# A change to a kernel

A Trainium2 kernel in Tile. Each change is traced through the code before it is run; then its result is given, and at the end why.

## The inputs

From the reference program:

~~~python
kernel_name = 'mk_decoder_preln_d2_seqx_r8_1c85c8'
~~~

The reference program's inputs, by name, type and shape:

~~~text
x: float32 [16, 128, 256]
ctx_2048: float32 [16, 128, 256]
mask_1xSxS2_ff0: float32 [1, 128, 128]
L0_attn_W_Q: float32 [16, 256, 128]
L0_attn_W_K: float32 [16, 256, 128]
L0_attn_W_V: float32 [16, 256, 128]
L0_attn_W_O: float32 [16, 128, 256]
L0_attn_b_Q: float32 [16, 128]
L0_attn_b_K: float32 [16, 128]
L0_attn_b_V: float32 [16, 128]
L0_attn_b_O: float32 [256]
L0_xattn_time_decay: float32 [256]
L0_xattn_time_first: float32 [256]
L0_ffn_router_w: float32 [16, 256]
L0_ffn_w_gate: float32 [16, 256, 176]
L0_ffn_w_up: float32 [16, 256, 176]
L0_ffn_w_down: float32 [16, 176, 256]
L0_ffn_sh_gate: float32 [256, 704]
L0_ffn_sh_up: float32 [256, 704]
L0_ffn_sh_down: float32 [704, 256]
L0_ffn_sh_gate_w: float32 [256, 1]
L1_attn_g_q: float32 [256]
L1_attn_Wq: float32 [256, 256]
L1_attn_bq: float32 [256]
L1_attn_g_kv: float32 [256]
L1_attn_Wkv: float32 [256, 512]
L1_attn_bkv: float32 [512]
L1_attn_g_head: float32 [16]
L1_attn_Wo: float32 [256, 256]
L1_attn_bo: float32 [256]
L1_xattn_Wq: float32 [256, 2048]
L1_xattn_bq: float32 [2048]
L1_xattn_Wk: float32 [256, 512]
L1_xattn_bk: float32 [512]
L1_xattn_Wv: float32 [256, 512]
L1_xattn_bv: float32 [512]
L1_xattn_Wo: float32 [2048, 256]
L1_xattn_qn_w: float32 [128]
L1_xattn_kn_w: float32 [128]
L1_ffn_w_gate: float32 [832, 256]
L1_ffn_w_up: float32 [832, 256]
L1_ffn_w_down: float32 [256, 832]
~~~

## The kernel

This version passes the check below. Parts that the changes do not touch are left out, as marked.

~~~python
import math
from contextlib import ExitStack
import concourse.bass as bass
import concourse.tile as tile
from concourse import mybir
from concourse.masks import make_identity
from concourse._compat import with_exitstack
F32 = mybir.dt.float32
BF16 = mybir.dt.bfloat16
I32 = mybir.dt.int32
AF = mybir.ActivationFunctionType
ALU = mybir.AluOpType
AX = mybir.AxisListType
PSUM = bass.MemoryType.PSUM
P = 128
B = 16
S = 128
D = 256
NK = D // P
G = 4
NG = B // G
GT = G * S
H = 16
DH = 128
HD1 = 16
NKV = 4
E = 16
TOPK = 4
IMOE = 176
CAP = B * S
ROWS = E * CAP
NTILES = B * TOPK + E - 1
ISH = 704
SHJ = (ISH + P - 1) // P
IFF = 832
FFJ = (IFF + P - 1) // P
LN_EPS = 1e-5
ATT_EPS = 1.1920928955078125e-07
RMS_EPS = 1e-6
Q_EPS = 1e-5
IGNORE = -100000.0
NEG = -1e38
MAGIC = 12582912.0
RSQ = 1.0 / math.sqrt(DH)
@with_exitstack
def decoder(ctx, tc, a, out):
    nc = tc.nc
    V, A, PE, GP = nc.vector, nc.scalar, nc.tensor, nc.gpsimd
    const = ctx.enter_context(tc.tile_pool(name="const", bufs=1))
    pools, accstack = {}, ExitStack()
    ctx.enter_context(accstack)
    def openacc():
        pools["acc"] = accstack.enter_context(tc.tile_pool(name="acc", bufs=1, space=PSUM, reuse_waits="tile"))
    openacc()
    def ps4(name, pool="main"):
        return pools[pool].tile([P, 4, P], F32, tag="ps", name=name)
    def ps1(name, pool="main"):
        return pools[pool].tile([P, 512], F32, tag="ps", name=name)
    def vector_load(name, shape, pool=const, eng=nc.scalar):
        t = pool.tile(list(shape), F32, tag=name, name=name)
        eng.dma_start(t, a[name])
        return t
    xg = [const.tile([P, G, D], F32, tag=f"x{g}", name=f"x{g}") for g in range(NG)]
    xt = [xg[b // G][:, b % G, :] for b in range(B)]
    def load_x(g, ts=(0, G)):
        lo, hi = ts
        nc.sync.dma_start(xg[g][:, lo:hi], a["x"][g * G + lo : g * G + hi].rearrange("t s d -> s t d"))
# ... lines 68 to 70 left out
    w0 = w0stack.enter_context(tc.tile_pool(name="w0", bufs=1, reuse_waits="tile"))
    wq = w0.tile([P, NK, H, DH], F32, name="wq")
    wk = w0.tile([P, NK, H, DH], F32, name="wk")
    wv = w0.tile([P, NK, H, DH], F32, name="wv")
    wo = w0.tile([P, H, D], F32, name="wo")
# ... lines 76 to 80 left out
        hs = slice(4 * r, 4 * r + 4)
# ... lines 82 to 87 left out
    ident = const.tile([P, P], F32, name="ident")
    make_identity(nc, ident)
    ident_b = const.tile([P, P], BF16, name="ident_b")
    GP.tensor_copy(ident_b, ident)
    ones = const.tile([P, P], F32, name="ones")
    V.memset(ones, 1.0)
    zeros_b = const.tile([1, 2 * D], BF16, name="zeros_b")
    V.memset(zeros_b, 0.0)
    mhalf = const.tile([P, 2 * H], F32, name="mhalf")
    GP.memset(mhalf, -0.5)
    ET, SPE = mybir.EngineType.PE, mybir.EngineType.SP
    tdecay = vector_load("L0_xattn_time_decay", [P, NK])
    tfirst = vector_load("L0_xattn_time_first", [P, NK])
    def power(v, n):
        power.last = GP.tensor_tensor(v, v, mhalf[:, :n], ALU.pow).ins
    def norm_stats(pool, g, n=G):
        st = pool.tile([P, G, 6], F32, tag="bnst", name="bnst")
        mv = pool.tile([P, G, 2], F32, tag="bnmv", name="bnmv")
        r = pool.tile([P, G], F32, tag="rstd", name="rstd")
        for t in range(G):
            V.bn_stats(st[:, t, :], xt[g * G + t])
            V.bn_aggr(mv[:, t, :], st[:, t, :])
            if (t + 1) % n == 0:
                ts = slice(t + 1 - n, t + 1)
                V.tensor_scalar_add(r[:, ts], mv[:, ts, 1], LN_EPS)
                power(r[:, ts], n)
        return mv, r
    def norm_rows(pool, g, mv, scale):
        hs = []
        for t in range(G):
            h = pool.tile([P, D], F32, tag="hrow", name="hrow", bufs=G)
            V.tensor_scalar(h, xt[g * G + t], mv[:, t, 0:1], scale[:, t : t + 1], ALU.subtract, ALU.mult)
            hs.append(h)
        return hs
    def norm_T(hs, dst, psum):
        pts = [ps4("lnT", psum) for _ in range(NK)]
        for t in range(G):
            for k in range(NK):
                PE.transpose(pts[k][:, t, :], hs[t][:, k * P : (k + 1) * P], ident)
        for k in range(NK):
            nc.any.tensor_copy(dst(k), pts[k])
    def by_tiles(hT, k):
        return hT[:, k, :].rearrange("p (t s) -> p t s", t=G)
    def rows_accumulator(name):
        acc = pools["acc"].tile([P, G, D], F32, tag="acc", name=name)
        for j in range(2):
            PE.matmul(
                acc[:, 2 * j : 2 * j + 2, :].rearrange("p t d -> p (t d)"), zeros_b[:, :P], zeros_b,
                start=True, stop=False, skip_group_check=True,
            )
        return acc
    def heads_out(acc, t, zT, w, h0, last):
        for i in range(4):
            ins = PE.matmul(
                acc[:, t, :], zT[:, i, :], w[:, h0 + i, :], start=False, stop=last and i == 3,
                skip_group_check=True,
            )
        return ins.ins
    def last_dim(v, n):
        return v.unsqueeze(len(v.shape)).to_broadcast(list(v.shape) + [n])
    def softmax(pool, sc, p):
        nmax = pool.tile([P, 4], F32, tag="nmax", name="nmax", bufs=3)
        softmax.last = V.tensor_reduce(nmax, sc, AX.X, ALU.max, negate=True).ins
        rs = pool.tile([P, 4], F32, tag="rsum", name="rsum", bufs=4)
        for i in range(4):
            A.activation(p[:, i, :], sc[:, i, :], AF.Exp, bias=nmax[:, i : i + 1], accum_out=rs[:, i : i + 1])
        return rs
    def normalised(p, rs):
        V.reciprocal(rs, rs)
        V.tensor_tensor(p, p, last_dim(rs, S), ALU.mult)
    def heads_T(pool, p):
        pt = ps4("pT")
        for i in range(4):
            PE.transpose(pt[:, i, :], p[:, i, :], ident)
        pT = pool.tile([P, 4, S], F32, tag="probT", name="probT", bufs=2)
        nc.any.tensor_copy(pT, pt)
        return pT
    def pipeline(n, stages):
        for step in range(n + max(lag for _, lag in stages)):
            for f, lag in stages:
                if 0 <= step - lag < n:
                    f(step - lag)
    NQ = H // 4
    def place(u):
        return u // (NQ * G), u // G % NQ, u % G
    SP = S + 1
    rt = ctx.enter_context(tc.tile_pool(name="rt", bufs=1, side="right", reuse_waits="tile"))
    wkvstack = ExitStack()
    wkp = wkvstack.enter_context(tc.tile_pool(name="wkv", bufs=1, side="right", reuse_waits="tile"))
    def flat(v):
        return v.rearrange("p t s -> p (t s)")
    wpad = []
    def wkv_setup():
        wneg = wkp.tile([P, NK], F32, name="wneg")
        A.activation(wneg, tdecay, AF.Exp)
        V.tensor_scalar_mul(wneg, wneg, -1.0)
        for k in range(NK):
            w = wkp.tile([P, G, SP], F32, tag=f"wpad{k}", name=f"wpad{k}")
            GP.tensor_copy(w, last_dim(wneg[:, k : k + 1], SP).to_broadcast([P, G, SP]))
            GP.memset(w[:, :, 0:1], NEG)
            wpad.append(w)
        return wneg
    behind = []
    UNIT, SMALL = 15, 3
    def take(steps, credit, unit=UNIT):
        credit += unit
        while steps and credit > 0:
            cost = next(steps[0], None)
            if cost is None:
                steps.pop(0)
            else:
                credit -= cost
        return min(credit, 0)
    def wkv(g, psum):
# ... lines 202 to 206 left out
        kp = [wkp.tile([P, G, SP], F32, tag=f"kp{k}", name=f"kp{k}") for k in range(NK)]
        yield 3
        hs = norm_rows(wkp, g, mv, rstd)
# ... lines 210 to 213 left out
        for k in range(NK):
            def padded(tag, first):
                r = wkp.tile([P, G, SP], F32, tag=tag, name=tag)
                if first is not None:
                    GP.memset(r[:, :, 0:1], first)
                return r, r[:, :, :S], r[:, :, 1:]
            def plain(tag):
                return wkp.tile([P, G, S], F32, tag=tag, name=tag)
# ... lines 222 to 271 left out
    dram = ctx.enter_context(tc.tile_pool(name="dram", bufs=1, space=bass.MemoryType.DRAM))
    hs = dram.tile([ROWS, D], F32, name="hs")
    idx = rt.tile([P, B, TOPK], I32, name="idx")
    wts = rt.tile([P, B, TOPK], F32, name="wts")
    sg = rt.tile([P, B], F32, name="sg")
    upto = rt.tile([P, B + 1, E], F32, name="upto")
    routed_T = {}
    rc = {}
    scatters = []
    def some_scatters(n, after=None):
        for f, t, k in scatters[:n]:
            with tc.issue_after(after) if after else ExitStack():
                f(t, k)
        del scatters[:n]
    def route_setup():
        rw = wkp.tile([P, NK, E + 1], F32, name="rw")
        nc.scalar.dma_start(rw, a["L0_ffn_router"].rearrange("(k p) e -> p k e", p=P))
        notfirst = wkp.tile([P, G, E], F32, name="notfirst")
        GP.memset(notfirst, 1.0)
        GP.memset(notfirst[:, :, 0:1], 0.0)
        before = wkp.tile([P, P], BF16, name="before")
# ... lines 293 to 296 left out
        ones_b = wkp.tile([P, P], BF16, name="ones_b")
        GP.memset(ones_b, 1.0)
        kth = wkp.tile([P, TOPK], F32, name="kth")
        for k in range(TOPK):
            GP.memset(kth[:, k : k + 1], float(k + 1))
        first = wkp.tile([P, E], F32, name="first")
# ... lines 303 to 305 left out
        pid = rt.tile([P, 1], F32, name="pid")
        GP.iota(pid, pattern=[[0, 1]], base=0, channel_multiplier=1, allow_small_or_imprecise_dtypes=True)
        jrow = rt.tile([P, P], F32, name="jrow")
        GP.iota(jrow, pattern=[[1, P]], base=0, channel_multiplier=0, allow_small_or_imprecise_dtypes=True)
        vals = rt.tile([P, 2, 2], F32, name="vals")
        start_ = rt.tile([P, 1], F32, name="start")
# ... lines 312 to 316 left out
        onehot = rt.tile([P, 2, E], F32, name="onehot")
        tie = rt.tile([P, 2], F32, name="tie")
# ... lines 319 to 323 left out
        zero = wkp.tile([P, 2 * D], F32, name="zero")
# ... lines 325 to 330 left out
    def route(g, psum):
# ... lines 332 to 334 left out
        def small(tag, shape, dt=F32):
            return wkp.tile(list(shape), dt, tag=tag, name=tag)
        tiles = slice(g * G, (g + 1) * G)
        mv, rstd = norm_stats(wkp, g)
        hg = rt.tile([P, G, D], F32, tag="hg", name="hg")
# ... lines 340 to 343 left out
        hT = rt.tile([P, NK, GT], F32, tag=f"hT{g}", name=f"hT{g}")
# ... lines 345 to 348 left out
        plg = pools[psum].tile([P, G, 32], F32, tag="ps", name="plg")
# ... lines 350 to 384 left out
        def count(src):
            V.tensor_tensor_scan(
                rank.rearrange("p t e -> p (t e)"), rc["notfirst"].rearrange("p t e -> p (t e)"),
                src.rearrange("p t e -> p (t e)"), 0.0, ALU.mult, ALU.add,
            )
# ... lines 390 to 407 left out
        pc = pools[psum].tile([P, 2, G, E], F32, tag="ps", name="pcnt")
# ... lines 409 to 424 left out
        def over_k(v):
            return v.unsqueeze(2).to_broadcast([P, G, TOPK, E])
# ... lines 427 to 436 left out
        def scatter(t, k):
            b = g * G + t
            ins = GP.indirect_dma_start(
                hs[:, :], bass.IndirectOffsetOnAxis(ap=idx[:, b, k : k + 1], axis=0), hg[:, t, :], None,
            ).ins
            tc.declare_no_dep(ins, group="hs", reason="no two tokens of an expert have one place")
            tc.add_to_no_dep_group("hs", ins)
# ... lines 444 to 447 left out
    def wkv_and_route(g, psum):
        yield from wkv(g, psum)
        yield from route(g, psum)
    psum0 = ExitStack()
    for name, n in (("main", 4), ("side", 2)):
        pools[name] = psum0.enter_context(tc.tile_pool(name=f"ps_{name}", bufs=n, space=PSUM, reuse_waits="tile"))
    with tc.tile_pool(name="l0", bufs=2, reuse_waits="tile") as wk0:
        hTs, qTs, kTs, live, accs, norms = {}, {}, {}, {}, {}, {}
        side, last_pool, credit = [], [], [0]
        bo_row = wk0.tile([P, D], F32, name="bo_row", bufs=1)
        def bias_rows():
            pb = ps1("pbo", "side")
            for k in range(NK):
                PE.transpose(pb[:, k * P : (k + 1) * P], bO[:, k : k + 1].to_broadcast([P, P]), ident)
            V.tensor_copy(bo_row, pb[:, :D])
        def norm0(g, part):
            if part == 0:
                norms[g] = norm_stats(wk0, g, G if g else G // 2)
            elif part == 1:
                norms[g] = norm_rows(wk0, g, *norms[g])
            else:
                hTs[g] = wk0.tile([P, NK, GT], F32, tag="hT", name="hT")
                norm_T(norms.pop(g), lambda k: by_tiles(hTs[g], k), "side")
        def add_bias(g):
            GP.tensor_tensor(xg[g], xg[g], bo_row.unsqueeze(1).to_broadcast([P, G, D]), ALU.add)
        def project(g, hq, i):
            h = 4 * hq + i
            for w, bias, dst, tag in ((wq, bQ, qTs, "qT"), (wk, bK, kTs, "kT")):
                pj = ps1("proj")
                for k in range(NK):
                    PE.matmul(pj, w[:, k, h, :], hTs[g][:, k, :], start=k == 0, stop=k == NK - 1)
                r = wk0.tile([P, GT], F32, tag=tag, name=tag, bufs=8)
                A.activation(r, pj, AF.Identity, bias=bias[:, h : h + 1])
                dst[g, hq, i] = r
        def scores(u):
# ... lines 483 to 487 left out
            sc = wk0.tile([P, 4, S], F32, tag="sc", name="sc", bufs=3)
# ... lines 489 to 499 left out
            v = wk0.tile([P, 4, DH], F32, tag="v", name="v", bufs=4)
# ... lines 501 to 503 left out
        def ahead(u):
            g, hq, t = place(u)
            if hq == NQ - 2 and t < 3 and g + 1 < NG:
                with tc.issue_after(softmax.last):
                    norm0(g + 1, t)
            if hq == 0 and t == 2:
                add_bias(g)
            if (u // G + 1) < NG * NQ:
                project(*place(u + G)[:2], t)
        def turn(u):
            p, v = live[u]
            live[u] = heads_T(wk0, p), v
        def values(u):
            g, hq, t = place(u)
            pT, v = live.pop(u)
            pz = ps4("z")
            for i in range(4):
                PE.matmul(pz[:, i, :], v[:, i, :], pT[:, i, :], start=True, stop=True)
            zT = wk0.tile([P, 4, S], F32, tag="zT", name="zT", bufs=2)
            V.tensor_tensor(zT, pz, last_dim(bV[:, 4 * hq : 4 * hq + 4], S), ALU.add)
            live[u] = zT
        def project_out(u):
            g, hq, t = place(u)
            if u + 4 >= NG * NQ * G:
                between(u + 4)
            if hq == 0 and t == 0:
                accs[g] = rows_accumulator("acc_l0")
            behind[:] = [heads_out(accs[g], t, live.pop(u), wo, 4 * hq, hq == NQ - 1)]
            if hq == NQ - 1 and t % 2 == 1:
                x = xg[g][:, t - 1 : t + 1, :]
                V.tensor_tensor(x, x, accs[g][:, t - 1 : t + 1, :], ALU.add)
                if t == G - 1:
                    side.append(wkv_and_route(g, "side" if g + 1 < NG else "main"))
        def between(u):
            some_scatters(2 if u < NG * NQ * G - 4 else 4, last_pool[0])
            with tc.issue_after(softmax.last):
                credit[0] = take(side, credit[0], 18)
# ... lines 541 to 545 left out
        with tc.manual_schedule(engines={ET}):
# ... lines 547 to 556 left out
    tps = psum1.enter_context(tc.tile_pool(name="tps", bufs=4, space=PSUM, reuse_waits="tile"))
    for name, n, bufs in (("acc", "acc1", 1), ("main", "ps1", 2)):
        pools[name] = psum2.enter_context(
            tc.tile_pool(name=n, bufs=bufs, space=PSUM, side="right", reuse_waits="tile")
        )
    qp = ctx.enter_context(tc.tile_pool(name="ternary", bufs=1, reuse_waits="tile"))
    moestack = ExitStack()
    shstack = ExitStack()
    big = ctx.enter_context(tc.tile_pool(name="big", bufs=1, reuse_waits="tile"))
    wbig = big.tile([P, NK * E * 2 * IMOE], F32, name="wbig")
    wgu = wbig.rearrange("p (k e i) -> p k e i", k=NK, e=E)
    mp = moestack.enter_context(tc.tile_pool(name="moe", bufs=3, reuse_waits="tile"))
    shp = shstack.enter_context(tc.tile_pool(name="shared", bufs=1, reuse_waits="tile"))
    wsh = shp.tile([P, 2 * NK * ISH + SHJ * D], F32, name="wsh")
# ... lines 571 to 585 left out
    HM = IMOE // 2
    wd = mp.tile([HM, E, 2, D], F32, name="wd", bufs=1)
    for j in range(2):
        nc.sync.dma_start(wd[:, :, j, :], a["L0_ffn_w_down"][:, j * HM : (j + 1) * HM, :].rearrange("e p d -> p e d"))
    acts, saccs, last_pe = {}, {}, []
    def sh_hidden(u):
# ... lines 592 to 594 left out
        pg, pu = tps.tile([P, GT], F32, tag="t", name="pg"), tps.tile([P, GT], F32, tag="t", name="pu")
# ... lines 596 to 603 left out
        s = shp.tile([P, GT], F32, tag="silu", name="silu", bufs=2)
        A.activation(s[:, :n], pg[:, :n], AF.Silu)
        act = shp.tile([P, GT], F32, tag="act", name="act", bufs=3)
        sh_hidden.last = V.tensor_tensor(act[:, :n], s[:, :n], pu[:, :n], ALU.mult).ins
        acts[u] = act
    def sh_down(u):
        g, j = divmod(u, SHJ)
        if j == 0:
            saccs[g] = rows_accumulator("acc_sh")
        acc, act = saccs[g], acts.pop(u)
        for t in range(G) if j < nfull else (0, 2, 1, 3):
            r, at = (slice(0, P), t) if j < nfull else (slice(t // 2 * HP, (t // 2 + 1) * HP), t % 2)
            ins = PE.matmul(
                acc[:, t, :], act[r, at * S : (at + 1) * S], wsd[r, j, :], start=False, stop=j == SHJ - 1,
                skip_group_check=True,
            )
        sh_down.last = ins.ins
        if j == SHJ - 1:
            for t in range(G):
                b = g * G + t
                V.scalar_tensor_tensor(xt[b], acc[:, t, :], sg[:, b : b + 1], xt[b], ALU.mult, ALU.add)
    why = "the map holds each of its candidates once"
    NB = 8
    held, where, live = {}, {}, {}
    def fetch(j):
        row = nc.values_load(
            tmapT[0:1, 1, j : j + 1], engines=[SPE], min_val=0, max_val=ROWS - P, skip_runtime_bounds_check_because=why,
        )
        where[j] = row
        hx = mp.tile([P, D], F32, tag="hx", name="hx", bufs=4)
        ins = nc.sync.dma_start(hx, hs[bass.ds(row, P), :]).ins
        tc.declare_no_dep(ins, group="stores", reason="each tile has rows of its own")
        tc.add_to_no_dep_group("fetches", ins)
        live[j] = hx
    tmapT = rt.tile([1, 2, P], I32, name="tmapT")
    def tile_map():
        per = rt.tile([P, 2, B], F32, name="per")
        for h in range(2):
            sel = mp.tile([P, B, E], F32, tag="ey", name="sel")
            V.tensor_tensor(
                sel, upto[:, 1:, :], rc["onehot"][:, h, :].unsqueeze(1).to_broadcast([P, B, E]), ALU.mult,
            )
            V.tensor_reduce(per[:, h, :], sel, AX.X, ALU.add)
        V.tensor_scalar(per, per, rc["start"], None, ALU.is_le)
        key = rt.tile([P, 2], F32, name="key")
        V.tensor_reduce(key, per, AX.X, ALU.add)
        V.scalar_tensor_tensor(key, key, 2.0 * P, rc["tie"], ALU.mult, ALU.add)
        diag = mp.tile([P, 2, P], F32, tag="hxT", name="diag")
        for h in range(2):
            V.tensor_scalar(diag[:, h, :], ident, key[:, h : h + 1], None, ALU.mult)
        yield UNIT
        pkey = ps1("pkey")
        with tc.issue_after(behind[0]):
            for h in range(2):
                PE.matmul(pkey[:, h * P : (h + 1) * P], ones, diag[:, h, :], start=True, stop=True)
        yield UNIT
        for h in range(2):
            lower = mp.tile([P, 2 * P], F32, tag="hx", name="lower", bufs=4)
            V.tensor_scalar(lower, pkey[:, : 2 * P], key[:, h : h + 1], None, ALU.is_lt)
            V.tensor_reduce(per[:, h, 0:1], lower, AX.X, ALU.add)
        for h in range(2):
            V.tensor_scalar(diag[:, h, :], rc["jrow"], per[:, h, 0:1], None, ALU.is_equal)
        yield UNIT
        pmap = ps1("pmap")
        with tc.issue_after(behind[0]):
            for j in range(2):
                for h in range(2):
                    PE.matmul(
                        pmap[0:1, j * P : (j + 1) * P], rc["vals"][:, j, h : h + 1], diag[:, h, :],
                        start=h == 0, stop=h == 1,
                    )
        V.tensor_copy(tmapT, pmap[0:1, : 2 * P].rearrange("p (j n) -> p j n", j=2))
        yield UNIT
    def map_and_first():
        yield from tile_map()
        while scatters:
            yield UNIT
        for j in range(2):
            fetch(j)
    steps = [tail, map_and_first()]
    def advance(u):
        behind[:] = last_pe
        with tc.issue_after(sh_hidden.last):
            advance.credit = take(steps, advance.credit)
        if u == 0:
            advance.power = power.last
        if u >= 2:
            some_scatters(4, advance.power)
    advance.credit = 0
    pipeline(NG * SHJ, [(sh_hidden, 0), (sh_down, 1), (advance, 0)])
    assert not steps and not scatters
    wkvstack.close()
    shstack.close()
    c1 = ctx.enter_context(tc.tile_pool(name="c1", bufs=1, side="right", reuse_waits="tile"))
    xa = ctx.enter_context(tc.tile_pool(name="xa", bufs=1, side="right", reuse_waits="tile"))
    rawstack = ExitStack()
    raw = rawstack.enter_context(tc.tile_pool(name="raw", bufs=1, side="right", reuse_waits="tile"))
    chores = []
    def load(t, src):
        chores.append(lambda: nc.sync.dma_start(t, src))
    def constant(name, shape, src=None):
        t = c1.tile(list(shape), F32, tag=name, name=name)
        load(t, a[name] if src is None else src)
        return t
    def broadcast_load(name, n):
        return constant(name, [P, n], a[name].partition_broadcast(P))
    def by_rows(name):
        return a[name].rearrange("(k p) n -> p k n", p=P)
# ... lines 712 to 725 left out
    def to_ints(dst, src, scale, lo, hi, eng):
        eng.tensor_scalar(src, src, scale, MAGIC, ALU.mult, ALU.add)
        ins = eng.tensor_scalar(src, src, MAGIC + hi, MAGIC + lo, ALU.min, ALU.max)
        A.activation(dst, src, AF.Copy, bias=-MAGIC)
        return ins.ins
    wq3 = {}
    def ternary(name, shape, loads):
        n = shape[1] * shape[2]
        got = {}
        def fetch_():
            w = got["raw"] = raw.tile([P, FFJ * D], F32, tag="raw", name="raw")
            loads(w[:, :n].rearrange("p (k n) -> p k n", k=shape[1]))
        def sums_(i):
            if i == 0:
                got["part"] = qp.tile([P, 4], F32, tag=f"{name}s", name=f"{name}s")
            with tc.issue_after(softmax.last):
                V.tensor_reduce(
                    got["part"][:, i : i + 1], got["raw"][:, i * n // 4 : (i + 1) * n // 4], AX.X, ALU.add,
                    apply_absolute_value=True,
                )
        def mean_():
            pm = ps1("wsum", "wide")
            PE.matmul(pm[:, 0:4], ones, got["part"], start=True, stop=True)
            mean = qp.tile([P, 1], F32, tag=f"{name}m", name=f"{name}m")
            V.tensor_reduce(mean, pm[:, 0:4], AX.X, ALU.add)
            V.tensor_scalar(mean, mean, 1.0 / (IFF * D), Q_EPS, ALU.mult, ALU.max)
            inv = qp.tile([P, 1], F32, tag=f"{name}i", name=f"{name}i")
            V.reciprocal(inv, mean)
            w = qp.tile(list(shape), BF16, tag=name, name=name)
            got["inv"] = inv
            wq3[name] = w, mean
        def ints_(i):
            at = slice(i * n // 4, (i + 1) * n // 4)
            to_ints(
                wq3[name][0].rearrange("p k n -> p (k n)")[:, at], got["raw"][:, at], got["inv"], -1.0, 1.0, GP,
            )
        def spaced(f, i):
            return [lambda: f(i), *nothing]
        nothing = [lambda: None]
        chores.extend([fetch_, *nothing * 9])
        for i in range(4):
# ... lines 767 to 770 left out
    def down_loads(w):
        nlast = IFF - (FFJ - 1) * P
        GP.memset(w[:, FFJ - 1, :], 0.0)
        src = a["L1_ffn_w_downT"]
        nc.sync.dma_start(w[:, : FFJ - 1, :], src[: (FFJ - 1) * P, :].rearrange("(j p) d -> p j d", p=P))
        nc.sync.dma_start(w[:nlast, FFJ - 1, :], src[(FFJ - 1) * P :, :])
    ternary("wgq", [P, NK, IFF], lambda w: nc.sync.dma_start(w, by_rows("L1_ffn_w_gateT")))
    ternary("wuq", [P, NK, IFF], lambda w: nc.sync.dma_start(w, by_rows("L1_ffn_w_upT")))
    ternary("wdq", [P, FFJ, D], down_loads)
    psum2.close()
    pools["wide"] = ctx.enter_context(tc.tile_pool(name="wide", bufs=4, space=PSUM, side="right", reuse_waits="tile"))
    def turn_in(j):
        hx = live[j]
        pt = tps.tile([P, NK, P], F32, tag="t", name="pht")
        for k in range(NK):
            PE.transpose(pt[:, k, :], hx[:, k * P : (k + 1) * P], ident)
        hT = mp.tile([P, NK, P], F32, tag="hxT", name="hxT")
        A.copy(hT, pt)
        live[j] = hT
    def inner(j):
        if j % NB == 0:
            _, vals = nc.values_load_multi_w_load_instructions(
                tmapT[0:1, 0, j : j + NB], engines=[ET], min_val=0, max_val=E - 1,
                skip_runtime_bounds_check_because=why,
            )
            for i, v in enumerate(vals):
                held[j + i] = v
        hT = live[j]
        pg = tps.tile([P, 2 * IMOE], F32, tag="t", name="pgu")
        for k in range(NK):
            PE.matmul(
                pg, hT[:, k, :], wgu[:, k, bass.ds(held[j], 1), :].rearrange("p e i -> p (e i)"),
                start=k == 0, stop=k == NK - 1,
            )
        s = mp.tile([P, IMOE], F32, tag="esilu", name="esilu", bufs=2)
        A.activation(s, pg[:, :IMOE], AF.Silu)
        act = mp.tile([P, IMOE], F32, tag="eact", name="eact")
        softmax.last = V.tensor_tensor(act, s, pg[:, IMOE:], ALU.mult).ins
        live[j] = act
    def turn_act(j):
        act = live[j]
        pt = tps.tile([P, NK, P], F32, tag="t", name="pat")
        for k in range(2):
            PE.transpose(pt[:HM, k, :], act[:, k * HM : (k + 1) * HM], ident)
        aT = mp.tile([HM, 2, P], F32, tag="eactT", name="eactT")
        V.tensor_copy(aT, pt[:HM])
        live[j] = aT
    def outer(j):
        aT = live.pop(j)
        py = tps.tile([P, D], F32, tag="t", name="pey")
        for k in range(2):
            ins = PE.matmul(
                py, aT[:, k, :], wd[:, bass.ds(held[j], 1), k, :].rearrange("p e d -> p (e d)"),
                start=k == 0, stop=k == 1,
            )
        last_pe[:] = [ins.ins]
        y = mp.tile([P, D], F32, tag="ey", name="ey")
        nc.any.tensor_copy(y, py)
        ins = nc.sync.dma_start(hs[bass.ds(where[j], P), :], y).ins
        for group in ("stores", "fetches", "gathers"):
            tc.declare_no_dep(ins, group=group, reason="each tile has rows of its own")
        tc.add_to_no_dep_group("stores", ins)
    U = B * NKV
    def flat2(v):
        return v.rearrange("p k n -> p (k n)")
    moments, rows = {}, {}
    def behind_maxima():
        return tc.issue_after(softmax.last) if softmax.last else ExitStack()
    def row_stats(b):
        st = xa.tile([P, 6], F32, tag="bnst", name="bnst", bufs=2)
        mv = xa.tile([P, 2], F32, tag="bnmv", name="bnmv", bufs=6)
        V.bn_stats(st, xt[b])
        V.bn_aggr(mv, st)
        r = xa.tile([P, 1], F32, tag="rstd", name="rstd", bufs=6)
        V.tensor_scalar_add(r, mv[:, 1:2], LN_EPS)
        power(r, 1)
        moments[b] = mv, r
    def row_norm(b):
        mv, r = moments.pop(b)
        h = xa.tile([P, D], F32, tag="hrow", name="hrow", bufs=4)
        with behind_maxima():
            V.tensor_scalar(h, xt[b], mv[:, 0:1], r, ALU.subtract, ALU.mult)
        return h
    def rows_T(h, name, hT=None):
        pt = ps1(name, "wide")
        for k in range(NK):
            PE.transpose(pt[:, k * S : (k + 1) * S], h[:, k * P : (k + 1) * P], ident)
        if hT is None:
            hT = xa.tile([P, NK, S], F32, tag=name, name=name, bufs=2)
        A.copy(flat2(hT), pt[:, :D])
        return hT
    gh = xa.tile([P, 1], F32, name="gh")
    V.memset(gh, 0.0)
    for i in range(4):
        load(gh[32 * i : 32 * i + HD1, :], a["L1_attn_g_head"])
    def scaled(w, k, g):
        with tc.issue_after(softmax.last):
            V.tensor_scalar_mul(w[:, k, :], w[:, k, :], g[:, k : k + 1])
# ... lines 869 to 871 left out
    def prepared():
        V.tensor_tensor(gh, gh, gh, ALU.mult)
        V.tensor_scalar_mul(gh, gh, 1.0 / math.sqrt(HD1))
        for i in range(4):
            V.tensor_tensor(gh, gh, ident[:, 32 * i + HD1 : 32 * i + HD1 + 1], ALU.add)
    spread, vaug = [], []
    for tag in ("hT3", "hg"):
        r = rt.tile([P, 2 * H, 32], F32, tag=tag, name="spread")
# ... lines 880 to 882 left out
    for i in range(2):
        r = xa.tile([P, H, 32], F32, tag=f"vaug{i}", name=f"vaug{i}")
# ... lines 885 to 887 left out
    def by_heads(v):
        return v.rearrange("p (h d) -> p h d", d=HD1)
    def sa_scale(c):
        mv, r = moments[c]
        ms = xa.tile([P, 1], F32, tag="ms", name="ms", bufs=2)
        with behind_maxima():
            V.tensor_scalar(ms, mv[:, 1:2], r, r, ALU.mult, ALU.mult)
        V.tensor_scalar_add(ms, ms, ATT_EPS)
        power(ms, 1)
        rows[c] = ms
    def sa_rows(c):
        with behind_maxima():
            V.tensor_tensor(moments[c][1], moments[c][1], rows[c], ALU.mult)
        rows[c] = row_norm(c)
    def sa_norm_T(c):
        hT1[c] = rows_T(rows.pop(c), "hT1")
    def sa_project(c):
        hT = hT1.pop(c)
# ... lines 906 to 909 left out
        r = xa.tile([P, 2 * D], F32, tag="qk", name="qk", bufs=2)
# ... lines 911 to 913 left out
        sq = xa.tile([P, 2 * H, HD1], F32, tag="sq1", name="sq1", bufs=1)
        A.activation(sq.rearrange("p h d -> p (h d)"), r, AF.Square)
        ss = xa.tile([P, 2 * H], F32, tag="ss1", name="ss1", bufs=2)
# ... lines 917 to 920 left out
    def turned(c, o, name):
        pt = ps4(name, "wide")
        for j in range(4):
            PE.transpose(pt[:, j, :], spread[c % 2][:, o + 4 * j : o + 4 * j + 4, :].rearrange("p h d -> p (h d)"), ident)
        return pt
    def sa_split(c):
        with tc.issue_after(softmax.late or softmax.last):
            V.tensor_tensor(
                spread[c % 2][:, :, :HD1], by_heads(qk1.pop(c)), last_dim(sums1.pop(c), HD1), ALU.mult,
            )
        pqT = turned(c, 0, "pqT")
        qT = xa.tile([P, 4, S], F32, tag="qT1", name="qT1", bufs=2)
        A.activation(qT, pqT, AF.Copy, scale=gh)
        pkT = turned(c, H, "pkT1")
        kT = xa.tile([P, 4, S], F32, tag="kT1", name="kT1", bufs=2)
        A.copy(kT, pkT)
        heads1[c] = qT, kT
    def sa_scores(c):
        qT, kT = heads1[c]
        ps = [ps4("sc1", "wide") for _ in range(4)]
        for j in range(4):
            for i in range(4):
                r = slice(32 * i, 32 * i + HD1)
                PE.matmul(ps[i][:, j, :], qT[r, j, :], kT[r, j, :], start=True, stop=True)
        nm = xa.tile([P, 4, 4], F32, tag="nm", name="nm", bufs=2)
        for i in range(4):
            V.tensor_reduce(nm[:, i, :], ps[i], AX.X, ALU.max, negate=True)
        V.tensor_copy(spread[c % 2][:, :H, HD1].rearrange("p (c i) -> p i c", i=4), nm)
    def sa_again(c):
        pq2 = turned(c, 0, "pq2T")
        q2T = xa.tile([P, 4, S], F32, tag="q2T", name="q2T")
        A.activation(q2T, pq2, AF.Copy, scale=gh)
        live1[c] = q2T
    def sa_exponents(c):
        q2T, (_, kT) = live1.pop(c), heads1.pop(c)
        ps = [ps4("scT", "wide") for _ in range(4)]
        for j in range(4):
            for i in range(4):
                r = slice(32 * i, 32 * i + 32)
                PE.matmul(ps[i][:, j, :], kT[r, j, :], q2T[r, j, :], start=True, stop=True)
        live1[c] = []
        for i in range(4):
            p = xa.tile([P, 4, S], F32, tag="probT1", name="probT1", bufs=4)
            A.activation(p, ps[i], AF.Exp)
            live1[c].append(p)
    def sa_values(c):
        ps, pz = live1.pop(c), ps4("zsT", "wide")
        for j in range(4):
            for i in range(4):
                PE.matmul(
                    pz[32 * i : 32 * i + 32, j, :], vaug[c % 2][:, 4 * j + i, :], ps[i][:, j, :],
                    start=True, stop=True,
                )
        z = xa.tile([P, 4, S], F32, tag="zsT", name="zsT")
        A.copy(z, pz)
        live1[c] = z
    def sa_back(c):
        zs, pz = live1.pop(c), ps4("zq", "wide")
        for j in range(4):
            PE.transpose(pz[:, j, :], zs[:, j, :], ident)
        heads_ = pz.rearrange("p c (i d) -> p (c i) d", d=32)
        rs = xa.tile([P, H], F32, tag="rs1", name="rs1", bufs=2)
        V.reciprocal(rs, heads_[:, :, HD1])
        z = xa.tile([P, H, HD1], F32, tag="z1", name="z1")
        V.tensor_tensor(z, heads_[:, :, :HD1], last_dim(rs, HD1), ALU.mult)
        live1[c] = z.rearrange("p h d -> p (h d)")
        GP.tensor_tensor(xt[c], xt[c], bo1, ALU.add)
    def sa_out_T(c):
        live1[c] = rows_T(live1[c], "z1T")
    def sa_out(c):
        zT = live1.pop(c)
        py = ps1("py1", "wide")
        for k in range(NK):
            PE.matmul(py[:, :D], zT[:, k, :], wo1[:, k, :], start=k == 0, stop=k == NK - 1)
        V.tensor_tensor(xt[c], xt[c], py[:, :D], ALU.add)
    early = ([(sa_out_T, 3)], [(sa_exponents, 4)], [(sa_values, 4)], [(sa_back, 4), (sa_norm_T, 6)])
    late = ([(sa_project, 5), (sa_again, 4), (sa_out, 3)], [], [], [(sa_scores, 5)])
    last = ([(row_stats, 6)], [(sa_scale, 6)], [(sa_rows, 6), (sa_split, 5)], [])
    apart = {}
    def pieces(table, u):
        b, n = divmod(u, NKV)
        for f, ahead in table[n]:
            if 0 <= b + ahead < B - apart.get(f, 0):
                f(b + ahead)
    backs = {}
    def back_rows(b, ks=range(TOPK)):
        if 0 in ks:
            backs[b] = rt.tile([P, TOPK, D], F32, tag=f"hT{b % 2}", name="back")
        r = backs[b]
        for k in ks:
            ins = GP.indirect_dma_start(
                r[:, k, :], None, hs[:, :], bass.IndirectOffsetOnAxis(ap=idx[:, b, k : k + 1], axis=0),
            ).ins
            tc.add_to_no_dep_group("gathers", ins)
    def back_sums(b):
        r = backs.pop(b)
        with tc.issue_after(softmax.last):
            for k in range(TOPK):
                V.scalar_tensor_tensor(xt[b], r[:, k, :], wts[:, b, k : k + 1], xt[b], ALU.mult, ALU.add)
    LAG, FIRST, APART = 6, 36, 2
    GATHER = TOPK + E - 1 + LAG + 2
    LEAD = 6 * NKV
    def beside(s):
        for _ in range(3):
            if s >= 1 and chores:
                chores.pop(0)()
        if s == FIRST + 4:
            assert not chores
            rawstack.close()
            prepared()
        b, r = divmod(s - GATHER, TOPK)
        if r == 0 and 0 <= b < B - 2:
            back_rows(b)
        b, r = divmod(s - GATHER - 6, TOPK)
        if r == 0 and 0 <= b < B:
            back_sums(b)
        u, r = divmod(s - FIRST, APART)
        if r == 0 and 0 <= u < LEAD:
            u -= LEAD
            for table in (early, late, last):
                pieces(table, u)
            for f, b, at in first_pieces:
                if u == at:
                    f(b)
        if s == NTILES + 2:
            load_weights()
    wkvx = wbig[:, : 2 * NK * NKV * DH].rearrange("p (w k n) -> p w k n", w=2, k=NK)
    wqx = wbig[:, 2 * NK * NKV * DH :][:, : NK * H * DH].rearrange("p (n k e) -> p n k e", n=NKV, k=NK)
    wox = wbig[:, 2 * NK * NKV * DH + NK * H * DH :][:, : H * D].rearrange("p (h e) -> p h e", h=H)
    def load_weights():
        w4 = NKV * DH
        nc.sync.dma_start(wkvx[:, 0], by_rows("L1_xattn_Wk"))
        for n in range(NKV):
            nc.sync.dma_start(wqx[:, n], by_rows("L1_xattn_Wq")[:, :, n * w4 : (n + 1) * w4])
            if n == 1:
                nc.sync.dma_start(wkvx[:, 1], by_rows("L1_xattn_Wv"))
    def load_last_weights():
        for n in range(NKV):
            nc.sync.dma_start(
                wox[:, 4 * n : 4 * n + 4, :],
                a["L1_xattn_Wo"].rearrange("(h p) n -> p h n", p=P)[:, 4 * n : 4 * n + 4, :],
            )
    hc = rt.tile([P, 2, 2, NK, S], F32, tag="hT2", name="hc")
    hTs, cTs = {}, {}
    def load_context(b):
        cTs[b] = hc[:, 0, b % 2]
        nc.sync.dma_start(cTs[b], a["ctxT"][:, b * S : (b + 1) * S].rearrange("(k p) n -> p k n", p=P))
    def norm_rows_x(b):
        rows[b] = row_norm(b)
    def norm_T_x(b):
        hTs[b] = rows_T(rows.pop(b), "hT", hc[:, 1, b % 2])
    first_pieces = [
        (load_context, 0, -10), (load_context, 1, -9), (row_stats, 0, -8), (norm_rows_x, 0, -7), (norm_T_x, 0, -6),
        (row_stats, 1, -2),
    ]
    softmax.late = None
    with tc.issue_after(sh_down.last):
        with tc.manual_schedule(engines={ET}):
            for s in range(NTILES + LAG):
                for f, lag in ((fetch, 0), (turn_in, 2), (inner, 3), (turn_act, 5), (outer, LAG)):
                    if 0 <= s - lag < NTILES and not (f is fetch and s in where):
                        f(s - lag)
# ... lines 1083 to 1086 left out
    for name, n in (("acc", 1), ("main", 3)):
        pools[name] = ctx.enter_context(tc.tile_pool(name=f"px_{name}", bufs=n, space=PSUM, reuse_waits="tile"))
    xp = ctx.enter_context(tc.tile_pool(name="x1", bufs=1, reuse_waits="tile"))
    qkw = xp.tile([P, 1], F32, name="qkw")
    V.tensor_tensor(qkw, qnw, knw, ALU.mult)
    kraw, kTs, vs, qTs, sqs, sums, rqs, live, accs = ({} for _ in range(9))
    def context_rows(b, w, name):
        pc = ps1(name, "wide")
        for k in range(NK):
            PE.matmul(pc, cTs[b][:, k, :], wkvx[:, w, k, :], start=k == 0, stop=k == NK - 1)
        return pc
    def keys(b):
        pk = context_rows(b, 0, "pk")
        kr = xp.tile([P, NKV, DH], F32, tag="kr", name="kr")
        V.tensor_tensor(flat2(kr), pk, bkx, ALU.add)
        sq = xp.tile([P, NKV, DH], F32, tag="sq", name="ksq", bufs=2)
        A.activation(sq, kr, AF.Square)
        rk = xp.tile([P, NKV], F32, tag="rk", name="rk", bufs=2)
        V.tensor_reduce(rk, sq, AX.X, ALU.add)
        keys.last = V.tensor_scalar(rk, rk, 1.0 / DH, RMS_EPS, ALU.mult, ALU.add).ins
        power(rk, NKV)
        GP.tensor_tensor(kr, kr, last_dim(rk, DH), ALU.mult)
        kraw[b] = kr
    def keys_T(b):
        kr = kraw.pop(b)
        pkT = ps4("pkT", "wide")
        for n in range(NKV):
            PE.transpose(pkT[:, n, :], kr[:, n, :], ident)
        kTs[b] = xp.tile([P, NKV, S], F32, tag="kT", name="kT", bufs=2)
        A.activation(kTs[b], pkT, AF.Copy, scale=qkw)
    def values_in(b):
        pv = context_rows(b, 1, "pv")
        vs[b] = xp.tile([P, NKV, DH], F32, tag="v", name="v", bufs=2)
        A.copy(flat2(vs[b]), pv)
    def project(u):
# ... lines 1122 to 1128 left out
        q = xp.tile([P, 4, S], F32, tag="qT", name="qT", bufs=3)
        with tc.issue_after(keys.last) if u == 0 else ExitStack():
            softmax.late = V.tensor_tensor(q, pj, last_dim(bqx[:, 4 * n : 4 * n + 4], S), ALU.add).ins
        sq = xp.tile([P, 4, S], F32, tag="sq", name="sq", bufs=2)
        A.activation(sq, q, AF.Square)
        qTs[u], sqs[u] = q, sq
    def query_sums(u):
        sq, ps = sqs.pop(u), ps1("ss")
        for i in range(4):
            PE.matmul(ps[32 * i : 32 * i + 32, :S], ones[:, :32], sq[:, i, :], start=True, stop=True)
        r = xp.tile([P, S], F32, tag="ss", name="ss", bufs=2)
        A.copy(r, ps[:, :S])
        sums[u] = ps, r
    def query_norms(u):
        ps, r = sums.pop(u)
        PE.transpose(ps[:, S : 2 * S], r, ident)
        rqs[u] = xp.tile([P, 4], F32, tag="rq", name="rq", bufs=3)
        V.tensor_scalar_add(rqs[u], ps[:, S : 2 * S].rearrange("p (i n) -> p i n", n=32)[:, :, 0], DH * RMS_EPS)
        power(rqs[u], 4)
        query_norms.last = power.last
    def scores(u):
        b, n = divmod(u, NKV)
        q, rq, psc = qTs.pop(u), rqs.pop(u), ps4("sc")
        for i in range(4):
            PE.matmul(psc[:, i, :], q[:, i, :], kTs[b][:, n, :], start=True, stop=True)
        sc = xp.tile([P, 4, S], F32, tag="sc", name="sc", bufs=3)
        for i in range(4):
            V.scalar_tensor_tensor(sc[:, i, :], psc[:, i, :], rq[:, i : i + 1], mask, ALU.mult, ALU.add)
        rs = softmax(xp, sc, sc)
        V.reciprocal(rs, rs)
        GP.tensor_tensor(sc, sc, last_dim(rs, S), ALU.mult)
        live[u] = sc
    def turn(u):
        pt = ps4("pT")
        for i in range(4):
            PE.transpose(pt[:, i, :], live[u][:, i, :], ident)
        pT = xp.tile([P, 4, S], F32, tag="probT", name="probT", bufs=2)
        nc.any.tensor_copy(pT, pt)
        live[u] = pT
    def values(u):
        b, n = divmod(u, NKV)
        pz = ps4("z")
        PE.matmul(
            pz.rearrange("p h q -> p (h q)"), vs[b][:, n, :], live[u].rearrange("p h q -> p (h q)"),
            start=True, stop=True,
        )
        zT = xp.tile([P, 4, S], F32, tag="zT", name="zT", bufs=2)
        A.activation(zT, pz, AF.Identity, bias=bvx[:, n : n + 1])
        live[u] = zT
# ... lines 1178 to 1190 left out
    def act_quant(src, n, tag, peaks=None, parts=None):
        step = xp.tile([P, 1], F32, tag=f"{tag}st", name=f"{tag}st", bufs=2)
# ... lines 1193 to 1197 left out
        sc = xp.tile([P, 1], F32, tag=f"{tag}sc", name=f"{tag}sc", bufs=2)
        V.reciprocal(sc, step)
        q = xp.tile([P, n], BF16, tag=f"{tag}q", name=f"{tag}q")
# ... lines 1201 to 1203 left out
    def transposed(q, n, tag, parts=None):
        nj = (n + P - 1) // P
        pq = pools["wide"].tile([P, nj, P], BF16, tag="ps", name=f"{tag}pT")
        qT = xp.tile([P, nj, P], BF16, tag=f"{tag}T", name=f"{tag}T")
        for lo, hi in parts or ((0, n),):
            for j in range(lo // P, (hi + P - 1) // P):
                m = min(P, n - j * P)
                PE.transpose(pq[:m, j, :], q[:, j * P : j * P + m], ident_b)
            nc.any.tensor_copy(qT[:, lo // P : hi // P, :], pq[:, lo // P : hi // P, :])
            if hi % P:
                nc.any.tensor_copy(qT[: hi % P, hi // P, :], pq[: hi % P, hi // P, :])
        return qT
    half = IFF // 2
    first, second, hidden, peaks = {}, {}, {}, {}
    def parts(b):
        return ((0, FFJ // 2 * P), (FFJ // 2 * P, IFF)) if b == B - 1 else None
    def ff_start(b):
        first[b] = act_quant(row_norm(b), D, "xq")
    def ff_first_T(b):
        xq, dx = first[b]
        hg = xp.tile([P, 1], F32, tag="hgst", name="hgst", bufs=2)
        V.tensor_scalar(hg, dx, wq3["wgq"][1], 0.5, ALU.mult, ALU.mult)
        gu = xp.tile([P, 1], F32, tag="gust", name="gust", bufs=2)
        V.tensor_scalar(gu, dx, wq3["wuq"][1], hg, ALU.mult, ALU.mult)
        first[b] = transposed(xq, D, "xq"), hg, gu
        hidden[b] = xp.tile([P, IFF], F32, tag="hh", name="hh")
    def ff_inner(b, c):
        xqT, hg, gu = first[b]
        cols = slice(c * half, (c + 1) * half)
        pg, pu = ps1("pg", "wide"), ps1("pu", "wide")
# ... lines 1234 to 1236 left out
        s = xp.tile([P, half], F32, tag="s", name="s", bufs=2)
# ... lines 1238 to 1241 left out
        if b >= B - 2:
            if c == 0:
                peaks[b] = xp.tile([P, 2], F32, tag="peaks", name="peaks", bufs=2)
# ... lines 1245 to 1249 left out
    def ff_ints(b):
        second[b] = act_quant(hidden.pop(b), IFF, "hq", peaks.get(b), parts(b))
    def ff_second_T(b):
        hq, dh = second[b]
        second[b] = transposed(hq, IFF, "hq", parts(b)), dh
    def ff_outer(b):
        hqT, dh = second.pop(b)
        py = ps1("py", "wide")
        for j in range(FFJ):
            m = min(P, IFF - j * P)
            PE.matmul(py[:, :D], hqT[:m, j, :], wq3["wdq"][0][:m, j, :], start=j == 0, stop=j == FFJ - 1)
        dd = xp.tile([P, 1], F32, tag="dd", name="dd", bufs=2)
        V.tensor_tensor(dd, dh, wq3["wdq"][1], ALU.mult)
        o = xp.tile([P, D], F32, tag="o", name="o", bufs=2)
        V.scalar_tensor_tensor(o, py[:, :D], dd, xt[b], ALU.mult, ALU.add)
        nc.sync.dma_start(out[b], o)
    def inner0(b):
        ff_inner(b, 0)
    def inner1(b):
        ff_inner(b, 1)
# ... lines 1270 to 1284 left out
    }
    def unit(f, u, step=None):
        if 0 <= u < U:
            f(u)
        for f_, n in ends.get((step, f.__name__), ()):
            f_(B - n)
# ... lines 1291 to 1294 left out
    with tc.manual_schedule(engines={ET}):
# ... lines 1296 to 1330 left out
    def columns(v, n):
        return np.ascontiguousarray(v.reshape(n, P).T)
# ... lines 1333 to 1345 left out
def kernel(**inputs):
# ... lines 1347 to 1350 left out
    args = {
        k: nc.dram_tensor(f"in_{k}_dram", v.shape, mybir.dt.from_np(v.dtype), kind="ExternalInput").ap()
        for k, v in arrays.items()
    }
    out = nc.dram_tensor("out_0_dram", (B, S, D), F32, kind="ExternalOutput").ap()
# ... lines 1356 to 1360 left out
~~~

## The check

Each version is built for the chip and then run in the instruction-level simulator with its race detector on. The run must end, and the outputs must be finite and agree with the reference within bounds. A version can fail by a data race, a semaphore race, a deadlock, NaN or inf, wrong values, a read of memory that it has not written, or a refusal by the build. The simulator fills memory that was never written with NaN and refuses most reads of bytes that still belong to an earlier tile. Tile gives a tile its slot at its first write; tiles of one tag take their slots in the order in which the code first writes them, while other ready work may be reordered; a deadlock over slots is found when the kernel is built.

## Change 1, to the kernel above

~~~diff
--- before.py
+++ after.py
@@ -636,6 +636,7 @@
         tc.add_to_no_dep_group("fetches", ins)
         live[j] = hx
     tmapT = rt.tile([1, 2, P], I32, name="tmapT")
+    nusedT = rt.tile([1, 1], I32, name="nusedT")
     def tile_map():
         per = rt.tile([P, 2, B], F32, name="per")
         for h in range(2):
@@ -647,6 +648,8 @@
         V.tensor_scalar(per, per, rc["start"], None, ALU.is_le)
         key = rt.tile([P, 2], F32, name="key")
         V.tensor_reduce(key, per, AX.X, ALU.add)
+        used = rt.tile([P, 2], F32, name="used")
+        V.tensor_scalar(used, key, float(B) - 0.5, None, ALU.is_lt)
         V.scalar_tensor_tensor(key, key, 2.0 * P, rc["tie"], ALU.mult, ALU.add)
         diag = mp.tile([P, 2, P], F32, tag="hxT", name="diag")
         for h in range(2):
@@ -672,6 +675,11 @@
                         pmap[0:1, j * P : (j + 1) * P], rc["vals"][:, j, h : h + 1], diag[:, h, :],
                         start=h == 0, stop=h == 1,
                     )
+            for h in range(2):
+                PE.matmul(
+                    pmap[0:1, 2 * P : 2 * P + 1], ones[:, 0:1], used[:, h : h + 1], start=h == 0, stop=h == 1,
+                )
+        V.tensor_copy(nusedT, pmap[0:1, 2 * P : 2 * P + 1])
         V.tensor_copy(tmapT, pmap[0:1, : 2 * P].rearrange("p (j n) -> p j n", j=2))
         yield UNIT
     def map_and_first():
@@ -782,12 +790,15 @@
     def turn_in(j):
         hx = live[j]
         pt = tps.tile([P, NK, P], F32, tag="t", name="pht")
-        for k in range(NK):
-            PE.transpose(pt[:, k, :], hx[:, k * P : (k + 1) * P], ident)
-        hT = mp.tile([P, NK, P], F32, tag="hxT", name="hxT")
-        A.copy(hT, pt)
-        live[j] = hT
-    def inner(j):
+        def products():
+            for k in range(NK):
+                PE.transpose(pt[:, k, :], hx[:, k * P : (k + 1) * P], ident)
+        def rest():
+            hT = mp.tile([P, NK, P], F32, tag="hxT", name="hxT")
+            A.copy(hT, pt)
+            live[j] = hT
+        return products, rest
+    def numbers(j):
         if j % NB == 0:
             _, vals = nc.values_load_multi_w_load_instructions(
                 tmapT[0:1, 0, j : j + NB], engines=[ET], min_val=0, max_val=E - 1,
@@ -795,41 +806,50 @@
             )
             for i, v in enumerate(vals):
                 held[j + i] = v
+    def inner(j):
         hT = live[j]
         pg = tps.tile([P, 2 * IMOE], F32, tag="t", name="pgu")
-        for k in range(NK):
-            PE.matmul(
-                pg, hT[:, k, :], wgu[:, k, bass.ds(held[j], 1), :].rearrange("p e i -> p (e i)"),
-                start=k == 0, stop=k == NK - 1,
-            )
-        s = mp.tile([P, IMOE], F32, tag="esilu", name="esilu", bufs=2)
-        A.activation(s, pg[:, :IMOE], AF.Silu)
-        act = mp.tile([P, IMOE], F32, tag="eact", name="eact")
-        softmax.last = V.tensor_tensor(act, s, pg[:, IMOE:], ALU.mult).ins
-        live[j] = act
+        def products():
+            for k in range(NK):
+                PE.matmul(
+                    pg, hT[:, k, :], wgu[:, k, bass.ds(held[j], 1), :].rearrange("p e i -> p (e i)"),
+                    start=k == 0, stop=k == NK - 1,
+                )
+        def rest():
+            s = mp.tile([P, IMOE], F32, tag="esilu", name="esilu", bufs=2)
+            A.activation(s, pg[:, :IMOE], AF.Silu)
+            act = mp.tile([P, IMOE], F32, tag="eact", name="eact")
+            softmax.last = V.tensor_tensor(act, s, pg[:, IMOE:], ALU.mult).ins
+            live[j] = act
+        return products, rest
     def turn_act(j):
         act = live[j]
         pt = tps.tile([P, NK, P], F32, tag="t", name="pat")
-        for k in range(2):
-            PE.transpose(pt[:HM, k, :], act[:, k * HM : (k + 1) * HM], ident)
-        aT = mp.tile([HM, 2, P], F32, tag="eactT", name="eactT")
-        V.tensor_copy(aT, pt[:HM])
-        live[j] = aT
+        def products():
+            for k in range(2):
+                PE.transpose(pt[:HM, k, :], act[:, k * HM : (k + 1) * HM], ident)
+        def rest():
+            aT = mp.tile([HM, 2, P], F32, tag="eactT", name="eactT")
+            V.tensor_copy(aT, pt[:HM])
+            live[j] = aT
+        return products, rest
     def outer(j):
         aT = live.pop(j)
         py = tps.tile([P, D], F32, tag="t", name="pey")
-        for k in range(2):
-            ins = PE.matmul(
-                py, aT[:, k, :], wd[:, bass.ds(held[j], 1), k, :].rearrange("p e d -> p (e d)"),
-                start=k == 0, stop=k == 1,
-            )
-        last_pe[:] = [ins.ins]
-        y = mp.tile([P, D], F32, tag="ey", name="ey")
-        nc.any.tensor_copy(y, py)
-        ins = nc.sync.dma_start(hs[bass.ds(where[j], P), :], y).ins
-        for group in ("stores", "fetches", "gathers"):
-            tc.declare_no_dep(ins, group=group, reason="each tile has rows of its own")
-        tc.add_to_no_dep_group("stores", ins)
+        def products():
+            for k in range(2):
+                ins = PE.matmul(
+                    py, aT[:, k, :], wd[:, bass.ds(held[j], 1), k, :].rearrange("p e d -> p (e d)"),
+                    start=k == 0, stop=k == 1,
+                )
+        def rest():
+            y = mp.tile([P, D], F32, tag="ey", name="ey")
+            nc.any.tensor_copy(y, py)
+            ins = nc.sync.dma_start(hs[bass.ds(where[j], P), :], y).ins
+            for group in ("stores", "fetches", "gathers"):
+                tc.declare_no_dep(ins, group=group, reason="each tile has rows of its own")
+            tc.add_to_no_dep_group("stores", ins)
+        return products, rest
     U = B * NKV
     def flat2(v):
         return v.rearrange("p k n -> p (k n)")
@@ -1018,6 +1038,7 @@
             for k in range(TOPK):
                 V.scalar_tensor_tensor(xt[b], r[:, k, :], wts[:, b, k : k + 1], xt[b], ALU.mult, ALU.add)
     LAG, FIRST, APART = 6, 36, 2
+    SURE = B * TOPK + LAG
     GATHER = TOPK + E - 1 + LAG + 2
     LEAD = 6 * NKV
     def beside(s):
@@ -1077,9 +1098,24 @@
     with tc.issue_after(sh_down.last):
         with tc.manual_schedule(engines={ET}):
             for s in range(NTILES + LAG):
-                for f, lag in ((fetch, 0), (turn_in, 2), (inner, 3), (turn_act, 5), (outer, LAG)):
-                    if 0 <= s - lag < NTILES and not (f is fetch and s in where):
-                        f(s - lag)
+                if s < NTILES and s not in where:
+                    fetch(s)
+                if 0 <= s - 3 < NTILES:
+                    numbers(s - 3)
+                if s == SURE:
+                    nused = nc.values_load(
+                        nusedT[0:1, 0:1], engines=[ET], min_val=SURE - LAG, max_val=NTILES,
+                        skip_runtime_bounds_check_because=why,
+                    )
+                stages = [
+                    f(s - lag) for f, lag in ((turn_in, 2), (inner, 3), (turn_act, 5), (outer, LAG))
+                    if 0 <= s - lag < NTILES
+                ]
+                with tc.If(nused > s - LAG) if s >= SURE else ExitStack():
+                    for products, _ in stages:
+                        products()
+                for _, rest in stages:
+                    rest()
                 beside(s)
             load_last_weights()
     moestack.close()
~~~

### Trace

1. The hunks, in order.
- `nusedT`: a new [1, 1] I32 tile in `rt`.
- `used`: a new [P, 2] F32 tile, `key < 15.5`, computed before `key` is rescaled.
- A third matmul group into `pmap[0:1, 256:257]`, copied to `nusedT`.
- `turn_in`, `inner`, `turn_act` and `outer` split into `products` (TensorE) and `rest`. All four use PSUM pool `tps`, tag "t". `numbers` takes over the register loads. `last_pe[:] = [ins.ins]` is dropped from `outer`.
- `SURE = B * TOPK + LAG` = 70.
- The loop loads `nused` on ET at s = 70 and puts all products of a step under `tc.If` from s = 70 on. The rests follow outside the `If`.

2. `used`. `per[p, h, b]` is 1 where the running count `upto` after row tile b is at most the candidate's `start`. `key` is the number of such b. `key` = 16 means even the final count does not pass the start, so the candidate is empty. `used` = 1 marks a filled candidate. `V.tensor_scalar(used, key, ...)` is traced before `V.scalar_tensor_tensor(key, key, 2.0 * P, ...)`, so it reads the unscaled count. All operands are fp32 in SBUF on VectorE.

3. The new group in `pmap`. `ps1` is [P, 512] fp32, one bank, and column 256 lies inside it. The order on TensorE is j = 0 (h = 0 start, h = 1), then j = 1, then the count (h = 0 start, h = 1). The Trainium skill, "PSUM — Partial Sum Buffer", states that matmuls start and complete in program order and that a start clears the written-bits of the bank but leaves the data. Each group is closed before the next start, so columns 0 to 255 keep their sums. `ones[:, 0:1]` is [128, 1] and `used[:, h : h + 1]` is [128, 1], which gives a [1, 1] output. Both copies out of `pmap` are on VectorE, after the matmuls. `nusedT` is written in `tile_map`, and `assert not steps` shows that this is traced before the load at s = 70.

4. Range of `nused`. There are 2048 tokens × 4 = 8192 rows, so at least 64 tiles are filled. The sum over 16 experts of ceil(c/128) is at most 64 + 15 = 79 = NTILES. This matches `min_val=SURE - LAG` = 64 and `max_val=NTILES`. The bound 79 needs fifteen experts to end in a tile holding a single row, or the equivalent extreme. With counts near 512 and remainders spread over 0 to 127, about 72 is expected. The lines that build `start`, `vals` and `tie` are left out.

5. The condition. The loop runs s = 0 to 84. At s = 70 the test is `nused > 64`, and at s = 84 it is `nused > 78`. The oldest tile of a step is `outer`'s j = s − 6, and the others are s − 5, s − 3 and s − 2. Filled candidates have smaller keys and rank first in the map. When the test is false, every tile of the step is ≥ nused and empty. Tile nused − 1 reaches `outer` at s = nused + 5, where `nused > nused − 1` holds. No filled tile loses a product. `numbers(s - 3)` runs before `inner(s - 3)` in the same step; at j = 72 it reads `tmapT[0:1, 0, 72:80]`, inside 128 columns.

6. Slots of tag "t". `tps` has `bufs=4`. A middle step, s = 40, makes four tiles: pht(38), pgu(37), pat(35) and pey(34). Each fits one bank: 1024, 1408, 1024 and 1024 bytes. In traced order all four are written before any rest reads them, so at most four of the step's tiles are live at once, which equals `bufs`. Does a product of step s need a rest of step s? `inner(37)` reads hT(37), made by the rest of step 39. `turn_act(35)` reads act(35) from step 38. `outer(34)` reads aT(34) from step 39. No product waits for its own step's rest. The slots are released by the rests of step s − 1, which are outside any `If` and depend only on earlier products. `sh_hidden`'s tiles of this tag are all traced earlier. No slot cycle forms.

7. The `live` dictionary. At step s, `turn_in` captures `live[s-2]` (the hx of `fetch(s-2)`) at call time, and its rest overwrites the entry afterwards. `outer` pops s − 6, set by the rest of `turn_act` at step s − 1. The keys of one step are distinct, so deferring the rests mixes nothing. SBUF tags: hx (`bufs=4`) has s, s − 1 and s − 2 live. hxT, eact and eactT (`bufs=3`) have at most 2, 3 and 2 live.

8. The removed `last_pe` assignment. Among the printed lines, only `advance` reads `last_pe`, and that pipeline is traced before the first `outer`. No wait goes with the removal.

9. The skipped branch. Take nused = 72. At s = 77, `72 > 71` holds and the products run. At s = 78, `72 > 72` is false. The transposes and matmuls into pht(76), pgu(75), pat(73) and pey(72) do not execute. Are the readers skipped too? The lines `for _, rest in stages: rest()` stand at the indentation of `with tc.If`, outside it, and there is no `Else`. So `A.copy(hT, pt)` reads pht(76), whose only writers are the skipped transposes. `A.activation(s, pg[:, :IMOE], AF.Silu)`, `V.tensor_copy(aT, pt[:HM])` and `nc.any.tensor_copy(y, py)` read likewise.

10. What those bytes are. The four banks last held the tiles of step 77 of the same tag. The new tiles never wrote them under their own names. The simulator refuses most reads of bytes that still belong to an earlier tile. The fact that the results only reach unused rows of `hs` does not matter, because the refusal comes at the read. This occurs at step nused + 6 for any nused ≤ 78, which step 4 makes nearly certain. Only nused = 79 skips nothing.

11. What the build meets first. The `If` body holds TensorE work only, `nused` is loaded only on ET, and the block lies inside `tc.manual_schedule` and `tc.issue_after`. The tiles are created outside the `If` and first written inside it. Whether the builder accepts a condition held on one engine, or a first write inside a conditional block, the Trainium skill does not say. A refusal is possible but does not follow from a printed line.

12. Weighing. Steps 2 to 8 close: the count, the condition and the slot budget hold, and filled tiles would get right values. Step 9 finds a fault that appears on every schedule once a branch is not taken: the unconditional rest reads a PSUM tile whose writes were skipped. A build refusal or a hang around the `If` would come earlier, but it is only possible. The forecast is a refused read of another tile's PSUM bytes, most likely at `A.copy(hT, pt)` in the first skipped step.

Verdict before the run: it reads memory that it has not written, or goes out of bounds (chance of passing: 14 in 100).

### Result

The version read memory that it had not written, or went out of bounds.

~~~text
RuntimeError: Attempt to read data for psum tensor pat_8549 (id: 861) accessed memory that's potentially conflicting with
  - pat_8493 (line 827, id: 853)
~~~

## Trying a fix

Steps 9 and 10 found it: `pat_8549` is a `turn_act` tile whose transposes were skipped, and its bytes still belong to `pat_8493`, from line 827. The repair must write all four stages' tiles outside the `If`, so the rests read owned, finite data while the products stay conditional.

~~~diff
--- before.py
+++ after.py
@@ -788,7 +788,11 @@
     psum2.close()
     pools["wide"] = ctx.enter_context(tc.tile_pool(name="wide", bufs=4, space=PSUM, side="right", reuse_waits="tile"))
+    def blank(t, s):
+        if s >= SURE:
+            PE.matmul(t, zeros_b[:, :P], zeros_b[:, : t.shape[-1]], start=True, stop=True)
     def turn_in(j):
         hx = live[j]
         pt = tps.tile([P, NK, P], F32, tag="t", name="pht")
+        blank(pt.rearrange("p k s -> p (k s)"), j + 2)
         def products():
             for k in range(NK):
@@ -810,4 +814,5 @@
         hT = live[j]
         pg = tps.tile([P, 2 * IMOE], F32, tag="t", name="pgu")
+        blank(pg[:, :], j + 3)
         def products():
             for k in range(NK):
@@ -826,4 +831,5 @@
         act = live[j]
         pt = tps.tile([P, NK, P], F32, tag="t", name="pat")
+        blank(pt.rearrange("p k s -> p (k s)"), j + 5)
         def products():
             for k in range(2):
@@ -837,4 +843,5 @@
         aT = live.pop(j)
         py = tps.tile([P, D], F32, tag="t", name="pey")
+        blank(py[:, :], j + LAG)
         def products():
             for k in range(2):
~~~

From step 70 each tile of tag "t" gets zeros from a one-row bf16 matmul before the `If`, which also takes its slot there; taken products start afresh and replace the zeros. Four tiles still fit four slots. Skipped tiles give zero rows to places of empty candidates. The remaining risk is how the skipped branch keeps TensorE's count for the rests: a count raised before the zero matmul lands would be a race. Chance of passing: 70 in 100.

The patched version passed the check.

From step 70 on, the zero matmul outside the `If` gives each tile a write on both paths, and the pass agrees with that. The "must" of the try is too strong: putting the rests under the condition as well was not tried. No race was reported for the one `nused` drawn, and the patched version was not run on a chip. This cures the read. It gives up part of the skip: every tile from step 70 gets a zero matmul, taken or not. "Skipped tiles give zero rows to places of empty candidates" rests on the left-out ranking lines for its places. The four `blank` calls were not tested singly.

## Why change 1 failed

The rule is the simulator's: a tile owns its slot's bytes only once it has written them. Before the change the transposes and matmuls ran for every tile, so each copy out had a write before it.

Likely only the checker objects (not run on a chip): the stale values are read only for empty tiles, and their results go to `hs` rows that likely no token occupies, as `idx` and `vals` are built in left-out lines.

The trace in hindsight. Steps 9 and 10 decided it. The counts hold on recomputation (`SURE` 70, s up to 84, tiles of 1024, 1408, 1024 and 1024 bytes).

Step 12 named another read as the most likely, `A.copy(hT, pt)`; the message names a tile that VectorE reads. `pht` is not made in steps 81 to 84.

The doubt of step 11 is settled: the builder accepted the condition held on ET and first writes inside the `If`. The failing run also shows `nused` below 79. Step 4's estimate of 72 was a guess, and step 5's ranking of filled tiles rested on the left-out lines that build `tie`, `start` and `vals`. The patched version passed, but it does not show where `nused` lay.

To carry over. When the writers of a tile move under `tc.If` and its readers stay outside, follow the untaken branch and check that some write still covers the region of that tile that is read, even where the result is never used.
